# A change to a kernel

A Trainium2 kernel in raw Bass. Each change is traced through the code before it is run; then its result is given, and at the end why.

## The inputs

From the reference program:

~~~python
kernel_name = 'mk_macaron_d1_jaxref_r2_87d737'
~~~

The reference program's inputs, by name, type and shape:

~~~text
L0_attn_x: float32 [2, 4096, 512]
L0_attn_Wq: float32 [512, 512]
L0_attn_Wk: float32 [512, 512]
L0_attn_Wv: float32 [512, 512]
L0_attn_Wo: float32 [512, 512]
L0_attn_bo: float32 [512]
L0_ffn_attn_mask: bool [2048, 2048]
L0_ffn_Wg: float32 [512, 16]
L0_ffn_Wq: float32 [16, 512, 64]
L0_ffn_bq: float32 [16, 64]
L0_ffn_Wkv: float32 [16, 512, 128]
L0_ffn_bkv: float32 [16, 128]
L0_ffn_Wo: float32 [16, 64, 512]
L0_ffn_bo: float32 [512]
L0_ffn_ln_g: float32 [512]
L0_ffn_ln_b: float32 [512]
~~~

## The kernel

This version passes the check below. Parts that the changes do not touch are left out, as marked.

~~~python
from contextlib import ExitStack
import concourse.bass as bass
from concourse import mybir
P = 128
BATCH, LEN, E = 2, 4096, 512
H, D = 16, 32
QUADS = P // D
GROUPS = E // P
C = 128
CHUNKS = LEN // C
DA = D + 1
TOK = BATCH * C
EPS = 1e-5
X_UP = 64.0
TOP = 2.0 ** 14
SUM_DOWN = 2.0 ** -27
V_SCALE = 2.0 ** -11
ATTN_UP = 2.0 ** 15
# ... lines 19 to 25 left out
HI, LO = 0, 1
PASSES = ((HI, HI), (HI, LO), (LO, HI))
SLOTS = 4
STACK = 3 * D
# ... lines 30 to 33 left out
class Signal:
    def __init__(self, sem, per, by=1, base=0):
        self.sem, self.per, self.by, self.base = sem, per, by, base
    def upto(self, i, k=0):
        return self.sem, self.at(i, k)
    def at(self, i, k=0):
        return i * (self.per * self.by) + (self.base + self.by * (k + 1))
def build(nc, x, Wq, Wk, Wv, Wo, attn_bo, ln_g, ln_b, out):
    with ExitStack() as ctx:
        def sb(name, shape, dt=F32):
            return ctx.enter_context(nc.sbuf_tensor(name, shape, dt))
# ... lines 45 to 48 left out
        def sig(name, per, by=1, base=0):
            return Signal(sem(name), per, by, base)
# ... lines 51 to 53 left out
        gain = sb("gain", [P, E])
        shift = sb("shift", [P, E])
        obias = sb("obias", [P, E])
        neg_half = sb("neg_half", [P, BATCH])
        ones_row = sb("ones_row", [1, P])
        norm_max = sb("norm_max", [1, 4])
        wT = [sb(f"wT{m}", [P, 2, GROUPS, E], F16) for m in range(4)]
# ... lines 61 to 70 left out
        out_scale = sb("out_scale", [P, 1])
        X = sb("X", [P, 2, BATCH, E])
        X1 = sb("X1", [P, BATCH, E])
        X1BO = sb("X1BO", [P, 2, BATCH, E])
# ... lines 75 to 79 left out
        stat2 = sb("stat2", [P, BATCH, 2])
        var0 = sb("var0", [P, BATCH])
        var1 = sb("var1", [P, BATCH])
        var2 = sb("var2", [P, BATCH])
        rstd0 = sb("rstd0", [P, BATCH])
        rstd1 = sb("rstd1", [P, BATCH])
        rstd2 = sb("rstd2", [P, BATCH])
# ... lines 87 to 89 left out
        XT = sb("XT", [P, 2, GROUPS, TOK], F16)
        PHI = sb("PHI", [P, 4, E])
        QN = sb("QN", [P, BATCH, H, SLOTS, D], F16)
        QS = [sb(f"QS{p}", [P, H, TOK], F16) for p in range(2)]
        KS = [sb(f"KS{p}", [P, H, TOK], F16) for p in range(2)]
        KN = [sb(f"KN{p}", [P, BATCH, H, SLOTS, D], F16) for p in range(2)]
        VN = [sb(f"VN{p}", [P, BATCH, 2, H, DA], F16) for p in range(2)]
        AM = sb("AM", [P, 4, E])
        A = sb("A", [P, BATCH, 2, GROUPS, E], F16)
        wnat = [A[:, m].rearrange("p f g q -> p (f g q)").bitcast(F32).rearrange("p (c e) -> p c e", c=GROUPS)
                for m in range(2)]
        wnat += [QS[m][:].rearrange("p h t -> p (h t)").bitcast(F32).rearrange("p (c e) -> p c e", c=GROUPS)
                 for m in range(2)]
        S = sb("S", [P, BATCH, 2, WIDTH])
        SC_HI = sb("SC_HI", [P, BATCH, 2, WIDTH], F16)
        SS = sb("SS", [P, BATCH, 2, WIDTH], F16)
        DEN = sb("DEN", [P, BATCH, 2, H // 2])
        RDEN = sb("RDEN", [P, BATCH, 2, H // 2])
        ATTN = sb("ATTN", [P, BATCH, 2, E], F16)
        AT = sb("AT", [P, BATCH, 2, E], F16)
# ... lines 110 to 115 stand in the diff
        PJ = [PJ2[:, i] for i in range(2)]
        SC = [ps(f"SC{i}") for i in range(2)]
        AV2 = ps("AV", (P, 2, E))
        w_loaded = [sem(f"w_loaded{m}") for m in range(4)]
# ... lines 120 to 141 left out
        stat2_raw, stat2_done = sig("stat2_raw", 2), sig("stat2_done", 2)
        var0_done, var1_done, var2_done = sig("var0_done", 1), sig("var1_done", 1), sig("var2_done", 1)
        neg_mean_done, offset1_done = sig("neg_mean_done", 1), sig("offset1_done", 1)
        rstd0_done, rstd1_done, rstd2_done = sig("rstd0_done", 1), sig("rstd1_done", 1), sig("rstd2_done", 1)
        x1bo_done = sig("x1bo_done", 1)
        g0_done, g2_done = sig("g0_done", 2), sig("g2_done", 2)
        x_gained, x1_done, xn_done = sig("x_gained", 2), sig("x1_done", 2), sig("xn_done", 2)
        x_hi, x_lo = sig("x_hi", 2), sig("x_lo", 2)
        q_filled, q_exp, q_relu = sig("q_filled", 2), sig("q_exp", 2), sig("q_relu", 2)
        q_phi, q_hi, q_lo, q_spread = sig("q_phi", 2), sig("q_hi", 2), sig("q_lo", 2), sig("q_spread", 2)
        k_filled, k_exp, k_relu = sig("k_filled", 2), sig("k_exp", 2), sig("k_relu", 2)
        k_phi, k_hi, k_lo, k_spread = sig("k_phi", 2), sig("k_hi", 2), sig("k_lo", 2), sig("k_spread", 2)
        v_filled, v_hi, v_lo = sig("v_filled", 2), sig("v_hi", 2), sig("v_lo", 2)
        x_turned = [sig(f"x_turned{b}", 1, 16) for b in range(BATCH)]
        q_turned = [sig(f"q_turned{b}", 1, 16) for b in range(BATCH)]
        k_turned = [sig(f"k_turned{b}", 1, 16) for b in range(BATCH)]
        attn_turned = [sig(f"attn_turned{b}", 1, 16) for b in range(BATCH)]
        sc_filled, sc_masked = sig("sc_filled", 8), sig("sc_masked", 4)
        sc_copied, sc_cut = sig("sc_copied", 4), sig("sc_cut", 4)
        a_hi, a_lo = sig("a_hi", 8), sig("a_lo", 8)
        a_lo_last = sig("a_lo_last", 4)
        av_filled, den_done, rden_done, attn_done = (sig("av_filled", 4), sig("den_done", 2),
                                                     sig("rden_done", 2), sig("attn_done", 2))
        st_filled = sig("st_filled", 4)
        s_added, s_hi, s_lo = sig("s_added", 2), sig("s_hi", 2), sig("s_lo", 2)
        attn_hi, attn_lo = sig("attn_hi", 2), sig("attn_lo", 2)
# ... lines 168 to 173 stand in the diff
        NORMS = AV2[:, 0]
        spare = [SC[0], SC[1], AV2[:, 1]]
        W_BANKS = PJ + [spare[k % 3] for k in range(4 * GROUPS - 2)]
        W_REUSE = len(PJ + spare)
        class Step:
# ... lines 179 to 181 left out
            def chunk(self, ahead):
                return self.t * 2 + (self.r + ahead)
            def parity(self, ahead):
                return (self.r + ahead) % 2
            def pair(self, ahead, by):
                return self.t * by + ((self.r + ahead) // 2 + 1) * by
            def has(self, ahead):
                return not self.number or 0 <= self.chunk(ahead) < steps
            def before(self):
                if self.number and self.chunk(0) == -1:
                    return Step(0, steps + 2)
# ... lines 193 to 201 left out
        def pair_wait(eng, sems, st, ahead, by):
            eng.wait_ge(sems[st.parity(ahead)], st.pair(ahead, by))
        passed = {e: sem(f"passed_{e}") for e in ("sp", "pool", "dve", "act")}
# ... lines 205 to 208 left out
        def _(sp):
            def load_x(i):
                sp.dma_start(X[:, i], x[:, i * C:(i + 1) * C, :].rearrange("b p e -> p b e")).then_inc(x_loaded[i], 16)
            load_x(0)
            sp.dma_start(gain[:], ln_g.rearrange("(a n) -> a n", a=1).to_broadcast([P, E])).then_inc(gain_loaded, 16)
            sp.dma_start(shift[:], ln_b.rearrange("(a n) -> a n", a=1).to_broadcast([P, E])).then_inc(shift_loaded, 16)
            def load_w(j):
                m = W_ORDER[j]
                sp.dma_start(wnat[m], weights[m].rearrange("(c p) e -> p c e", p=P)).then_inc(w_loaded[m], 16)
            def load_bias():
                sp.dma_start(obias[:], attn_bo.rearrange("(a n) -> a n", a=1).to_broadcast([P, E])).then_inc(obias_loaded, 16)
# ... lines 220 to 223 left out
            def ops(st):
                s, n, f, back = st.chunk(0), st.chunk(1), st.chunk(2), st.chunk(-1)
                PROJECT, ATTEND, FRONT, FINISH = st.has(1), st.has(0), st.has(2), st.has(-1)
                class Ops:
                    def turn_x(b):
                        if not FRONT:
                            return
                        if PROJECT:
                            sp.wait_ge(*v_filled.upto(n, b))
                            stand(sp, "sp")
                        sp.wait_ge(*x_lo.upto(f, b))
# ... lines 235 to 237 left out
                    def turn_k(b):
                        if not PROJECT:
                            return
                        if FINISH:
                            sp.wait_ge(*sc_filled.upto(back, 4 * b + 3))
                            stand(sp, "sp")
                        sp.wait_ge(*k_lo.upto(n, b))
                        stand(sp, "sp")
                        sp.wait_ge(*k_spread.upto(n, b))
                        stand(sp, "sp")
                        sp.dma_start_transpose(KS[st.parity(1)][:, :, b * C:(b + 1) * C],
                                               KN[st.parity(1)][:, b].rearrange("p h s d -> p (h s d)")).then_inc(k_turned[b].sem, 16)
                    def turn_q(b):
                        if not PROJECT:
                            return
                        if FINISH:
                            sp.wait_ge(*av_filled.upto(back, 2 * b + 1))
                            stand(sp, "sp")
                        else:
                            sp.wait_ge(wT_hi, (4 if ATTEND else 3) * GROUPS)
                        sp.wait_ge(*q_lo.upto(n, b))
                        stand(sp, "sp")
                        sp.wait_ge(*q_spread.upto(n, b))
                        stand(sp, "sp")
                        sp.dma_start_transpose(QS[st.parity(1)][:, :, b * C:(b + 1) * C],
                                               QN[:, b].rearrange("p h s d -> p (h s d)")).then_inc(q_turned[b].sem, 16)
                    def turn_attn(b):
                        if not ATTEND:
                            return
                        if FINISH:
                            sp.wait_ge(*out_filled.upto(back, b))
                            stand(sp, "sp")
                        sp.wait_ge(*attn_lo.upto(s, b))
# ... lines 271 to 276 stand in the diff
                prev.turn_q(0)
                prev.turn_attn(0)
                prev.turn_q(1)
                prev.turn_attn(1)
# ... lines 281 to 298 left out
            run(sp, body)
            def closing():
                fourth, third, second = ops(Step(0, steps - 3)), ops(Step(0, steps - 2)), ops(Step(0, steps - 1))
                fourth.turn_q(0)
                fourth.turn_attn(0)
                fourth.turn_attn(1)
                fourth.turn_x(0)
                fourth.turn_x(1)
                fourth.turn_q(1)
# ... lines 308 to 319 stand in the diff
        def _(pool):
            g = nc.gpsimd
            count = [0]
            def link(ins):
                count[0] += 1
                ins.then_inc(pool_step, 1)
                pool.wait_ge(pool_step, count[0])
            g.memset(neg_half[:], -0.5)
# ... lines 328 to 338 left out
            def ops(st):
                s, n, f, back = st.chunk(0), st.chunk(1), st.chunk(2), st.chunk(-1)
                PROJECT, ATTEND, FRONT, FINISH = st.has(1), st.has(0), st.has(2), st.has(-1)
                class Ops:
                    def x1_bias():
# ... lines 344 to 348 left out
                        if FINISH:
                            pool.wait_ge(*x2_done.upto(back, 1))
                        g.tensor_tensor(X1BO[:, st.parity(1)], X1[:],
                                        obias[:].unsqueeze(1).to_broadcast([P, BATCH, E]), ALU.add).then_inc(x1bo_done.sem, 1)
                    def rstd0_of_x():
# ... lines 354 to 359 left out
                        g.tensor_scalar(var0[:], stat0[:, :, 1], 1.0 + EPS, EPS * EPS, ALU.mult, ALU.add).then_inc(var0_done.sem, 1)
                        pool.wait_ge(*var0_done.upto(f))
                        g.tensor_tensor(rstd0[:], var0[:], neg_half[:], ALU.pow).then_inc(rstd0_done.sem, 1)
                    def rstd1_of_x1():
# ... lines 364 to 370 left out
                        g.tensor_scalar(var1[:], stat1[:, :, 1], 1.0, EPS, ALU.mult, ALU.add).then_inc(var1_done.sem, 1)
                        g.tensor_tensor(neg_mean[:], stat1[:, :, 0], minus_one[:], ALU.mult).then_inc(neg_mean_done.sem, 1)
                        pool.wait_ge(*var1_done.upto(f))
                        g.tensor_tensor(rstd1[:], var1[:], neg_half[:], ALU.pow).then_inc(rstd1_done.sem, 1)
                        pool.wait_ge(*neg_mean_done.upto(f))
                        pool.wait_ge(*rstd1_done.upto(f))
                        g.tensor_tensor(offset1[:], neg_mean[:], rstd1[:], ALU.mult).then_inc(offset1_done.sem, 1)
                    def rstd2_of_x2():
                        if not FINISH:
                            return
                        if st.has(-2):
                            pool.wait_ge(*g2_done.upto(st.chunk(-2), 1))
                        pool.wait_ge(*stat2_done.upto(back, 1))
                        stand(pool, "pool")
# ... lines 385 to 397 stand in the diff
                        k = b * GROUPS + hg
                        pool.wait_ge(*sc_copied.upto(s, k // 2))
                        stand(pool, "pool")
                        am = AM[:, k % 4].rearrange("p (h q) -> p h q", h=QUADS)
                        g.affine_select(out=am, in_=am, compare_op=ALU.is_ge, fill=0.0, base=0,
                                        pattern=[[0, QUADS], [1, C]], channel_multiplier=-1).then_inc(sc_cut.sem, 1)
                    def split_a(b, hg):
                        if not ATTEND:
                            return
                        k = b * GROUPS + hg
# ... lines 408 to 480 left out
            def closing():
                fourth, third, second, last = ops(Step(0, steps - 3)), ops(Step(0, steps - 2)), ops(Step(0, steps - 1)), ops(Step(0, steps))
# ... lines 483 to 495 left out
                third.rstd2_of_x2()
# ... lines 497 to 508 left out
                third.spread_q(1)
                second.split_a(0, 0)
                third.split_s(0)
                second.split_a(0, 2)
# ... lines 513 to 521 stand in the diff
        def _(act):
            a = nc.scalar
            act.wait_ge(consts_done, 1)
            a.activation(spark[:], low_rows[:], ACT.Exp)
# ... lines 526 to 531 left out
            def w_half(j, c):
                m, k = W_ORDER[j], j * GROUPS + c
                act.wait_ge(w_scaled, j + 1)
                act.wait_ge(wT_filled, k + 1)
                a.activation(wT[m][:, HI, c], W_BANKS[k][:], ACT.Copy, scale=w_scale[:, m:m + 1]).then_inc(wT_hi, 1)
            def ops(st):
                s, n, f, back = st.chunk(0), st.chunk(1), st.chunk(2), st.chunk(-1)
                PROJECT, ATTEND, FRONT, FINISH = st.has(1), st.has(0), st.has(2), st.has(-1)
                class Ops:
                    def next_x():
                        if not st.has(4) or (st.number and st.chunk(4) < 2):
                            return
                        act.wait_ge(*x_gained.upto(f, 1))
                        stand(act, "act")
                        start = st.chunk(4) * C
                        a.dma_start(X[:, st.parity(4)], x[:, bass.ds(start, C), :].rearrange("b p e -> p b e")).then_inc(x_loaded[st.parity(4)], 16)
                    def store_y():
                        if not FINISH:
                            return
# ... lines 551 to 569 stand in the diff
                        act.wait_ge(*rstd0_done.upto(f))
                        if not PROJECT:
                            act.wait_ge(gain_scaled, 1)
                        else:
                            act.wait_ge(*x_lo.upto(n, b))
                        a.activation(TP[b][:], gain[:], ACT.Identity, bias=1.0, scale=rstd0[:, b:b + 1]).then_inc(g0_done.sem, 1)
# ... lines 576 to 590 stand in the diff
                            return
                        act.wait_ge(*offset1_done.upto(f))
                        if ATTEND:
                            act.wait_ge(*attn_lo.upto(s, b))
                        a.activation(TP[b][:], X1[:, b], ACT.Identity, bias=offset1[:, b:b + 1],
                                     scale=rstd1[:, b:b + 1]).then_inc(xn_done.sem, 1)
                    def x_half(b):
# ... lines 598 to 602 left out
                        a.activation(XH[:, b, HI], TP[b][:], ACT.Copy, scale=X_UP).then_inc(x_hi.sem, 1)
                    def exp_relu_k(b):
# ... lines 605 to 607 left out
                        if not ATTEND:
# ... lines 609 to 611 left out
                        a.activation(PHI[:, b], PJ[b], ACT.Exp, scale=inv_scale[:, 1:2]).then_inc(k_exp.sem, 1)
                        a.activation(PJ[b], PJ[b], ACT.Relu, scale=inv_scale[:, 1:2]).then_inc(k_relu.sem, 1)
                    def exp_relu_q(b):
# ... lines 615 to 621 left out
                        a.activation(PHI[:, 2 + b], PJ[b], ACT.Exp, scale=inv_scale[:, 0:1]).then_inc(q_exp.sem, 1)
                        a.activation(PJ[b], PJ[b], ACT.Relu, scale=inv_scale[:, 0:1]).then_inc(q_relu.sem, 1)
                    def q_half(b):
# ... lines 625 to 629 left out
                        a.activation(QN[:, b, :, Q_HI:Q_LO], PJ[b].rearrange("p (h d) -> p h d", d=D).unsqueeze(2).to_broadcast([P, H, Q_LO - Q_HI, D]),
                                     ACT.Copy, scale=f_scale[:, 0:1]).then_inc(q_hi.sem, 1)
                    def k_half(b):
# ... lines 633 to 637 left out
                        a.activation(KN[st.parity(1)][:, b, :, K_HI], PHI[:, b].rearrange("p (h d) -> p h d", d=D),
                                     ACT.Copy, scale=f_scale[:, 1:2]).then_inc(k_hi.sem, 1)
                    def copy_scores(b, hg):
# ... lines 641 to 648 left out
                        a.activation(AM[:, k % 4], SC[hg % 2][:], ACT.Copy, scale=SUM_DOWN).then_inc(sc_copied.sem, 1)
# ... lines 650 to 795 left out
            def closing():
                fourth, third, second, last = ops(Step(0, steps - 3)), ops(Step(0, steps - 2)), ops(Step(0, steps - 1)), ops(Step(0, steps))
                fourth.back_scale(1)
# ... lines 799 to 802 left out
                fourth.split_a(1, 2)
                fourth.split_a(1, 3)
                fourth.exp_relu_q(1)
# ... lines 806 to 811 stand in the diff
                fourth.normalise(0)
                fourth.normalise(1)
                fourth.x_half(0)
# ... lines 815 to 818 left out
                third.copy_scores(0, 3)
                third.split_a(0, 0)
                third.split_a(0, 1)
# ... lines 822 to 828 stand in the diff
                third.exp_relu_k(1)
                third.k_half(0)
                third.k_half(1)
# ... lines 832 to 840 left out
                third.split_a(1, 2)
                third.split_a(1, 3)
                third.q_half(1)
# ... lines 844 to 849 stand in the diff
                third.s_half(0)
                third.attn_half(1)
                third.v_half(1)
                third.s_half(1)
                second.split_a(1, 0)
                second.sums(0)
# ... lines 856 to 874 stand in the diff
            v = nc.vector
            count = [0]
            def link(ins):
                count[0] += 1
                ins.then_inc(dve_setup, 1)
# ... lines 880 to 887 left out
            def half_gain():
                dve.wait_ge(gain_loaded, 16)
                v.tensor_scalar(gain[:], gain[:], 0.5, None, ALU.mult).then_inc(gain_scaled, 1)
            def half_shift():
                dve.wait_ge(shift_loaded, 16)
                v.tensor_scalar(shift[:], shift[:], 0.5, None, ALU.mult).then_inc(shift_scaled, 1)
# ... lines 894 to 897 left out
            def top_norm(j):
                dve.wait_ge(norm_turned, j + 1)
                v.tensor_reduce(norm_max[:, j:j + 1], NORMS[0:1, j * P:(j + 1) * P], mybir.AxisListType.X, ALU.max).then_inc(norm_max_done, 1)
            def scale_w(j):
                m = W_ORDER[j]
                at = slice(m, m + 1)
# ... lines 904 to 907 left out
                v.tensor_scalar(w_scale[:, at], rpow2[:, at], TOP / HALF_EXP, None, ALU.mult).then_inc(w_scaled, 1)
                dve.wait_ge(w_scaled, j + 1)
            def scale_rest(j):
                m = W_ORDER[j]
                at = slice(m, m + 1)
                if m < 2:
# ... lines 914 to 916 left out
                    ins = v.tensor_scalar(f_scale[:, at], f_scale[:, at], TOP, None, ALU.mult)
                    if j == 1:
                        link(ins)
                        link(v.tensor_tensor(den_eps[:], f_scale[:, 0:1], f_scale[:, 1:2], ALU.mult))
                        ins = v.tensor_scalar(den_eps[:], den_eps[:], SUM_DOWN * ATTN_UP, EPS, ALU.mult, ALU.mult)
                    ins.then_inc(scales_done, 1)
# ... lines 923 to 927 left out
            def w_low(j, c):
                m, k = W_ORDER[j], j * GROUPS + c
                dve.wait_ge(wT_hi, k + 1)
                v.scalar_tensor_tensor(wT[m][:, LO, c], W_BANKS[k][:], w_scale[:, m:m + 1], wT[m][:, HI, c],
                                       ALU.mult, ALU.subtract).then_inc(wT_lo, 1)
            def ops(st):
                s, n, f, back = st.chunk(0), st.chunk(1), st.chunk(2), st.chunk(-1)
                PROJECT, ATTEND, FRONT, FINISH = st.has(1), st.has(0), st.has(2), st.has(-1)
                class Ops:
# ... lines 937 to 1014 left out
                    def phi_q(b):
# ... lines 1016 to 1018 left out
                        v.scalar_tensor_tensor(PJ[b], PHI[:, 2 + b], 1.0, PJ[b],
                                               ALU.min, ALU.add).then_inc(q_phi.sem, 1)
                    def low_q(b):
# ... lines 1022 to 1024 left out
                        v.scalar_tensor_tensor(QN[:, b, :, Q_LO], PJ[b].rearrange("p (h d) -> p h d", d=D), f_scale[:, 0:1],
                                               QN[:, b, :, Q_HI], ALU.mult, ALU.subtract).then_inc(q_lo.sem, 1)
                    def phi_k(b):
# ... lines 1028 to 1030 left out
                        v.scalar_tensor_tensor(PHI[:, b], PHI[:, b], 1.0, PJ[b],
                                               ALU.min, ALU.add).then_inc(k_phi.sem, 1)
                    def low_k(b):
# ... lines 1034 to 1036 left out
                        v.scalar_tensor_tensor(KN[st.parity(1)][:, b, :, K_LO], PHI[:, b].rearrange("p (h d) -> p h d", d=D), f_scale[:, 1:2],
                                               KN[st.parity(1)][:, b, :, K_HI], ALU.mult, ALU.subtract).then_inc(k_lo.sem, 1)
                    def low_v(b):
# ... lines 1040 to 1042 left out
                        v.scalar_tensor_tensor(VN[st.parity(1)][:, b, LO, :, 0:D], PJ[b].rearrange("p (h d) -> p h d", h=H),
                                               V_SCALE, VN[st.parity(1)][:, b, HI, :, 0:D],
                                               ALU.mult, ALU.subtract).then_inc(v_lo.sem, 1)
# ... lines 1046 to 1052 left out
                    def quotient(b):
# ... lines 1054 to 1056 left out
                        if FINISH and PROJECT:
                            dve.wait_ge(*y_done.upto(back, b))
                        elif PROJECT:
                            dve.wait_ge(*x1_done.upto(f, b))
                        else:
                            dve.wait_ge(*sc_masked.upto(s, BATCH * GROUPS - 1))
                        av = AV2[:, :, 0:WIDTH].rearrange("p f (h d) -> p f h d", d=DA)
                        v.tensor_tensor((TP if PROJECT else SC)[b][:].rearrange("p (f h d) -> p f h d", f=2, d=D), av[:, :, :, 0:D],
                                        RDEN[:, b].unsqueeze(3).to_broadcast([P, 2, H // 2, D]),
                                        ALU.mult).then_inc(attn_done.sem, 1)
                    def add_s(b):
                        if not (ATTEND and PROJECT):
# ... lines 1069 to 1073 left out
                        v.scalar_tensor_tensor(S[:, b], AV2[:, :, 0:WIDTH], SUM_DOWN, S[:, b],
                                               ALU.mult, ALU.add).then_inc(s_added.sem, 1)
                    def attn_low(b):
                        if not ATTEND:
                            return
                        dve.wait_ge(*attn_hi.upto(s, b))
                        v.scalar_tensor_tensor(ATTN[:, b, LO], (TP if PROJECT else SC)[b][:], ATTN_UP, ATTN[:, b, HI],
                                               ALU.mult, ALU.subtract).then_inc(attn_lo.sem, 1)
                    def add_out(b):
                        if not ATTEND:
                            return
                        dve.wait_ge(*out_filled.upto(s, b))
                        if b == 0:
# ... lines 1087 to 1092 stand in the diff
                        if not ATTEND:
                            return
                        dve.wait_ge(*x2_done.upto(s, b))
                        if FINISH:
                            dve.wait_ge(*stat2_done.upto(back, b))
                        v.bn_stats(raw2[:, b], X2[:, b]).then_inc(stat2_raw.sem, 1)
                    def out_mean(b):
                        if not ATTEND:
                            return
                        if FINISH and b == 0:
                            dve.wait_ge(*y_done.upto(back, 1))
                            dve.wait_ge(*var2_done.upto(back))
                        dve.wait_ge(*stat2_raw.upto(s, b))
                        stand(dve, "dve")
                        v.bn_aggr(stat2[:, b], raw2[:, b]).then_inc(stat2_done.sem, 1)
                    def back_gain(b):
                        if not FINISH:
                            return
                        dve.wait_ge(*stat2_done.upto(back, b))
# ... lines 1112 to 1128 stand in the diff
                        dve.wait_ge(*x2_gained.upto(back, b))
                        if b == 0 and st.has(-2):
                            dve.wait_ge(*y_stored.upto(st.chunk(-2)))
                        v.scalar_tensor_tensor(Y[:, b], TP[b][:], stat2[:, b, 0:1], shift[:],
                                               ALU.add, ALU.add).then_inc(y_done.sem, 1)
                return Ops
            def body(st):
                now, prev = ops(st), ops(st.before())
                prev.back_y(0)
# ... lines 1138 to 1146 left out
                prev.attn_low(0)
# ... lines 1148 to 1275 left out
            def closing():
                fourth, third, second, last = ops(Step(0, steps - 3)), ops(Step(0, steps - 2)), ops(Step(0, steps - 1)), ops(Step(0, steps))
# ... lines 1278 to 1322 left out
                third.back_y(1)
# ... lines 1324 to 1334 left out
                third.attn_low(1)
# ... lines 1336 to 1338 left out
                second.mask(1, 2)
                second.mask(1, 3)
                second.split_a(1, 1)
# ... lines 1342 to 1373 stand in the diff
            t_ = nc.tensor
            pe.wait_ge(consts_done, 1)
            def w_turn(j, c):
                m, k = W_ORDER[j], j * GROUPS + c
# ... lines 1378 to 1380 left out
                for o in range(GROUPS):
                    ins = t_.transpose(W_BANKS[k][:, o * P:(o + 1) * P],
                                       wnat[m][:, o, c * P:(c + 1) * P], ident[:])
                ins.then_inc(wT_filled, 1)
            def turn_norm(j):
                m = W_ORDER[j]
                pe.wait_ge(norm2_done, j + 1)
                t_.transpose(NORMS[0:1, j * P:(j + 1) * P], norm2[:, m:m + 1], ident[:]).then_inc(norm_turned, 1)
            def spread_norm(j):
                pe.wait_ge(norm_max_done, j + 1)
                t_.matmul(NORMS[:, j * P:j * P + 1], ones_row[:], norm_max[:, j:j + 1], start=True, stop=True).then_inc(norm_spread, 1)
            def ops(st):
                s, n, f, back = st.chunk(0), st.chunk(1), st.chunk(2), st.chunk(-1)
                PROJECT, ATTEND, FRONT, FINISH = st.has(1), st.has(0), st.has(2), st.has(-1)
                cur = st.parity(0)
                def project(m_, b, filled):
                    todo = [(c, w, m) for c in range(GROUPS) for w, m in PASSES]
                    for c, w, m in todo:
                        ins = t_.matmul(PJ[b], XT[:, w, c, b * C:(b + 1) * C], wT[m_][:, m, c, :],
                                        start=(c, w, m) == todo[0], stop=(c, w, m) == todo[-1])
                    ins.then_inc(filled.sem, 1)
                class Ops:
                    def project_q(b):
                        if not PROJECT:
                            return
                        if not ATTEND:
                            pe.wait_ge(wT_lo, 2 * GROUPS)
                        pe.wait_ge(*k_phi.upto(n, b))
                        project(0, b, q_filled)
                    def project_k(b):
                        if not PROJECT:
                            return
                        if not ATTEND:
                            pe.wait_ge(wT_lo, GROUPS)
                        pe.wait_ge(*x_turned[b].upto(n))
                        if FINISH:
                            pe.wait_ge(*x2_done.upto(back, b))
# ... lines 1418 to 1420 left out
                    def project_v(b):
                        if not PROJECT:
                            return
                        if not ATTEND:
                            pe.wait_ge(wT_lo, 3 * GROUPS)
                        pe.wait_ge(*q_lo.upto(n, b))
                        project(2, b, v_filled)
                    def scores(b, hg):
# ... lines 1429 to 1431 left out
                        if hg == 0:
                            if not FINISH:
                                pe.wait_ge(wT_lo, 4 * GROUPS)
# ... lines 1435 to 1443 left out
                        for h in range(QUADS):
                            head = hg * QUADS + h
                            ins = t_.matmul(SC[hg % 2][:, h * C:(h + 1) * C], KS[cur][0:STACK, head, b * C:(b + 1) * C],
                                            QS[cur][0:STACK, head, b * C:(b + 1) * C], start=True, stop=True)
                        ins.then_inc(sc_filled.sem, 1)
                    def attend(b, hf):
                        if not ATTEND:
                            return
                        if PROJECT:
                            pe.wait_ge(*a_lo.upto(s, b * GROUPS + 2 * hf + 1))
# ... lines 1454 to 1464 left out
                        for j in range(H // 2):
# ... lines 1466 to 1470 left out
                            for w, m in PASSES:
                                ins = t_.matmul(to, A[:, b, w, hg, h * C:(h + 1) * C], VN[cur][:, b, m, head, :],
                                                start=False, stop=(w, m) == PASSES[-1])
                        ins.then_inc(av_filled.sem, 1)
                    def update(b, hf):
                        if not (ATTEND and PROJECT):
                            return
                        pe.wait_ge(*attn_done.upto(s, b))
                        for j in range(H // 2):
                            head = hf * (H // 2) + j
                            stack = KN[cur][:, b, head].rearrange("p s d -> p (s d)")
                            for m in (HI, LO):
                                ins = t_.matmul(AV2[:, hf, j * DA:(j + 1) * DA], stack, VN[cur][:, b, m, head, :],
                                                start=m == HI, stop=m == LO)
                        ins.then_inc(st_filled.sem, 1)
                    def project_out(b):
                        if not ATTEND:
                            return
                        pe.wait_ge(*attn_turned[b].upto(s))
                        if PROJECT:
                            pe.wait_ge(*v_lo.upto(n, b))
                        else:
                            pe.wait_ge(*x2_done.upto(back, b))
# ... lines 1494 to 1499 stand in the diff
            def body(st):
                now, prev = ops(st), ops(st.before())
                prev.scores(1, 3)
# ... lines 1503 to 1506 left out
                prev.project_v(0)
                prev.attend(1, 0)
                prev.attend(1, 1)
                prev.project_v(1)
                now.scores(0, 0)
                now.scores(0, 1)
                prev.project_out(0)
# ... lines 1514 to 1570 left out
            def closing():
                fourth, third, second = ops(Step(0, steps - 3)), ops(Step(0, steps - 2)), ops(Step(0, steps - 1))
                fourth.scores(1, 3)
                fourth.attend(0, 1)
                fourth.project_q(1)
                fourth.update(0, 0)
                fourth.update(0, 1)
# ... lines 1578 to 1586 stand in the diff
                third.scores(0, 3)
                fourth.project_out(0)
                fourth.project_out(1)
                third.project_k(0)
# ... lines 1591 to 1601 left out
                third.project_v(0)
# ... lines 1603 to 1608 left out
                third.project_v(1)
# ... lines 1610 to 1615 left out
                second.attend(0, 1)
                second.scores(1, 3)
                third.project_out(0)
                second.attend(1, 0)
# ... lines 1620 to 1626 stand in the diff
def kernel(**inputs):
    import numpy as _np
    import concourse.bacc as _bacc
# ... lines 1630 to 1644 left out
~~~

## The check

Each version is built for the chip and then run in the instruction-level simulator with its race detector on. The run must end, and the outputs must be finite and agree with the reference within bounds. A version can fail by a data race, a semaphore race, a deadlock, NaN or inf, wrong values, a read of memory that it has not written, or a refusal by the build. The simulator fills memory that was never written with NaN and refuses most reads of bytes that still belong to an earlier tile.

## Change 1, to the kernel above

~~~diff
--- before.py
+++ after.py
@@ -110,6 +110,7 @@
         X2 = sb("X2", [P, BATCH, E])
         Y = sb("Y", [P, BATCH, E])
         raw2 = sb("raw2", [P, BATCH, 6])
+        raw2_part = sb("raw2_part", [P, 2, 6])
         wsq = AM
         TP = [ps(f"TP{i}") for i in range(2)]
         PJ2 = ps("PJ", (P, 2, E))
@@ -168,6 +169,8 @@
         out_filled, x2_done = sig("out_filled", 2), sig("x2_done", 2)
         x2_gained, y_done = sig("x2_gained", 2), sig("y_done", 2)
         y_stored = sig("y_stored", 1, 16)
+        x2_shifted, u_scaled, y_summed = sig("x2_shifted", 2), sig("u_scaled", 2), sig("y_summed", 2)
+        var2_tile, rstd2_tile, y_last = sig("var2_tile", 2), sig("rstd2_tile", 2), sig("y_last", 2)
         steps = CHUNKS
         weights = (Wq, Wk, Wv, Wo)
         W_ORDER = (1, 0, 2, 3)
@@ -271,6 +274,9 @@
                         stand(sp, "sp")
                         sp.dma_start_transpose(AT[:, b].rearrange("p f (c t) -> p (f c) t", t=C),
                                                ATTN[:, b].rearrange("p f e -> p (f e)")).then_inc(attn_turned[b].sem, 16)
+                    def store_tile(b):
+                        sp.wait_ge(*y_summed.upto(0, b))
+                        sp.dma_start(out[b, bass.ds(back * C, C), :], Y[:, b]).then_inc(y_stored.sem, 16)
                 return Ops
             def body(st):
                 now, prev = ops(st), ops(st.before())
@@ -308,12 +314,14 @@
                 fourth.turn_k(1)
                 third.turn_k(0)
                 third.turn_q(0)
-                third.turn_attn(0)
                 third.turn_k(1)
                 third.turn_q(1)
+                third.turn_attn(0)
                 third.turn_attn(1)
                 second.turn_attn(0)
                 second.turn_attn(1)
+                second.store_tile(0)
+                second.store_tile(1)
             closing()
             sp.wait_ge(y_stored.sem, y_stored.at(steps - 1, 2))
         @block.gpsimd
@@ -385,13 +393,24 @@
                         g.tensor_scalar(var2[:], stat2[:, :, 1], 1.0 + EPS, EPS * EPS, ALU.mult, ALU.add).then_inc(var2_done.sem, 1)
                         pool.wait_ge(*var2_done.upto(back))
                         g.tensor_tensor(rstd2[:], var2[:], neg_half[:], ALU.pow).then_inc(rstd2_done.sem, 1)
+                    def x2_shift(b):
+                        pool.wait_ge(*x_gained.upto(back, b))
+                        pool.wait_ge(*x2_done.upto(back, b if ATTEND else 2 * b))
+                        g.tensor_tensor(X[:, st.parity(-1), b], X2[:, b], shift[:], ALU.add).then_inc(x2_shifted.sem, 1)
                     def rstd2_of_tile(b):
-                        if b == 0 and st.has(-2):
+                        end = back - (steps - 2)
+                        if ATTEND:
                             pool.wait_ge(*g2_done.upto(st.chunk(-2), 1))
+                        else:
+                            pool.wait_ge(*u_scaled.upto(0, b))
                         pool.wait_ge(*stat2_done.upto(back, b))
-                        g.tensor_scalar(var2[:, b:b + 1], stat2[:, b, 1:2], 1.0 + EPS, EPS * EPS, ALU.mult, ALU.add).then_inc(var2_done.sem, 1)
-                        pool.wait_ge(*var2_done.upto(back, b))
-                        g.tensor_tensor(rstd2[:, b:b + 1], var2[:, b:b + 1], neg_half[:, b:b + 1], ALU.pow).then_inc(rstd2_done.sem, 1)
+                        g.tensor_scalar(var2[:, b:b + 1], stat2[:, b, 1:2], 1.0 + EPS, EPS * EPS, ALU.mult, ALU.add).then_inc(var2_tile.sem, 1)
+                        pool.wait_ge(*var2_tile.upto(end, b))
+                        g.tensor_tensor(rstd2[:, b:b + 1], var2[:, b:b + 1], neg_half[:, b:b + 1], ALU.pow).then_inc(rstd2_tile.sem, 1)
+                    def sum_y(b):
+                        pool.wait_ge(*u_scaled.upto(0, b))
+                        pool.wait_ge(*x2_shifted.upto(0, b))
+                        g.tensor_tensor(Y[:, b], Y[:, b], X[:, st.parity(-1), b], ALU.add).then_inc(y_summed.sem, 1)
                     def cut(b, hg):
                         if not (ATTEND and PROJECT):
                             return
@@ -513,9 +532,16 @@
                 third.split_s(1)
                 second.split_a(1, 0)
                 second.split_a(1, 2)
-                second.rstd2_of_x2()
                 third.x1_bias()
+                second.x2_shift(0)
+                second.rstd2_of_tile(0)
+                second.x2_shift(1)
+                second.rstd2_of_tile(1)
+                second.sum_y(0)
+                second.sum_y(1)
+                last.x2_shift(0)
                 last.rstd2_of_tile(0)
+                last.x2_shift(1)
                 last.rstd2_of_tile(1)
             closing()
         @block.scalar
@@ -551,19 +577,14 @@
                         act.wait_ge(*y_done.upto(back, 1))
                         stand(act, "act")
                         a.dma_start(out[:, bass.ds(back * C, C), :].rearrange("b p e -> p b e"), Y[:]).then_inc(y_stored.sem, 16)
-                    def back_scale_part(h):
-                        half = slice(h * E // 2, (h + 1) * E // 2)
-                        act.wait_ge(*rstd2_done.upto(back, 1))
-                        act.wait_ge(*attn_lo.upto(back, 1))
-                        act.wait_ge(*y_done.upto(st.chunk(-2), 1))
-                        a.activation((TP[1], SC[0])[h][:, half], gain[:, half], ACT.Identity, bias=1.0, scale=rstd2[:, 1:2]).then_inc(g2_done.sem, 1)
-                    def store_part(h):
-                        half = slice(h * E // 2, (h + 1) * E // 2)
-                        act.wait_ge(*y_done.upto(back, 1 + h))
-                        a.dma_start(out[1, bass.ds(back * C, C), half], Y[:, 1, half]).then_inc(y_stored.sem, 16)
-                    def store_tile(b):
-                        act.wait_ge(*y_done.upto(back, b))
-                        a.dma_start(out[b, bass.ds(back * C, C), :], Y[:, b]).then_inc(y_stored.sem, 16)
+                    def scale_u(b):
+                        act.wait_ge(*x2_gained.upto(back, b))
+                        act.wait_ge(*rstd2_tile.upto(0, b))
+                        act.wait_ge(*y_stored.upto(st.chunk(-2)))
+                        a.activation(Y[:, b], TP[b][:], ACT.Copy, scale=rstd2[:, b:b + 1]).then_inc(u_scaled.sem, 1)
+                    def store_last(b):
+                        act.wait_ge(*y_last.upto(0, b))
+                        a.dma_start(out[b, bass.ds(back * C, C), :], X[:, st.parity(-1), b]).then_inc(y_stored.sem, 16)
                     def front_scale(b):
                         if not FRONT:
                             return
@@ -576,15 +597,11 @@
                     def back_scale(b):
                         if not FINISH:
                             return
-                        act.wait_ge(*rstd2_done.upto(back, 0 if ATTEND else b))
+                        act.wait_ge(*rstd2_done.upto(back))
                         if FRONT:
                             act.wait_ge(*x1_done.upto(f, b))
-                        elif PROJECT:
+                        else:
                             act.wait_ge(*x_lo.upto(n, b))
-                        else:
-                            act.wait_ge(*attn_lo.upto(back, b))
-                            if not ATTEND:
-                                act.wait_ge(*y_done.upto(st.chunk(-2), b))
                         a.activation(TP[b][:], gain[:], ACT.Identity, bias=1.0, scale=rstd2[:, b:b + 1]).then_inc(g2_done.sem, 1)
                     def normalise(b):
                         if not FRONT:
@@ -806,6 +823,7 @@
                 fourth.attn_half(0)
                 fourth.q_half(1)
                 fourth.v_half(0)
+                fourth.store_y()
                 fourth.sums(1)
                 fourth.k_half(1)
                 fourth.attn_half(1)
@@ -822,7 +840,6 @@
                 third.split_a(0, 2)
                 fourth.s_half(1)
                 third.split_a(0, 3)
-                fourth.store_y()
                 third.exp_relu_k(0)
                 third.back_scale(0)
                 third.back_scale(1)
@@ -844,6 +861,7 @@
                 second.split_a(0, 0)
                 second.split_a(0, 1)
                 third.sums(1)
+                third.store_y()
                 third.v_half(0)
                 second.split_a(0, 2)
                 second.split_a(0, 3)
@@ -856,19 +874,13 @@
                 second.split_a(1, 1)
                 second.split_a(1, 2)
                 second.split_a(1, 3)
-                third.store_y()
                 second.attn_half(0)
                 second.sums(1)
                 second.attn_half(1)
-                second.back_scale(0)
-                second.back_scale(1)
-                second.store_y()
-                last.back_scale(0)
-                last.back_scale_part(0)
-                last.back_scale_part(1)
-                last.store_tile(0)
-                last.store_part(0)
-                last.store_part(1)
+                second.scale_u(0)
+                second.scale_u(1)
+                last.store_last(0)
+                last.store_last(1)
             closing()
         @block.vector
         def _(dve):
@@ -1087,6 +1099,8 @@
                             dve.wait_ge(*x1bo_done.upto(s))
                         if FINISH:
                             dve.wait_ge(*x2_gained.upto(back, b))
+                            if not PROJECT:
+                                dve.wait_ge(*x2_shifted.upto(0, b))
                         v.scalar_tensor_tensor(X2[:, b], PJ[b], out_scale[:], X1BO[:, st.parity(0), b],
                                                ALU.mult, ALU.add).then_inc(x2_done.sem, 1)
                     def out_stats(b):
@@ -1112,17 +1126,35 @@
                         dve.wait_ge(*g2_done.upto(back, b))
                         v.scalar_tensor_tensor(TP[b][:], X2[:, b], stat2[:, b, 0:1], TP[b][:],
                                                ALU.subtract, ALU.mult).then_inc(x2_gained.sem, 1)
-                    def back_gain_part(h):
+                    def add_out_part(h):
                         half = slice(h * E // 2, (h + 1) * E // 2)
-                        dve.wait_ge(*stat2_done.upto(back, 1))
-                        dve.wait_ge(*g2_done.upto(back, 1 + h))
-                        v.scalar_tensor_tensor((TP[1], SC[0])[h][:, half], X2[:, 1, half], stat2[:, 1, 0:1], (TP[1], SC[0])[h][:, half],
+                        dve.wait_ge(*out_filled.upto(s, 1 + h))
+                        dve.wait_ge(*x1bo_done.upto(s))
+                        dve.wait_ge(*x2_gained.upto(back, 1))
+                        dve.wait_ge(*x2_shifted.upto(0, 1))
+                        v.scalar_tensor_tensor(X2[:, 1, half], (PJ[1], SC[0])[h][:, half], out_scale[:], X1BO[:, st.parity(0), 1, half],
+                                               ALU.mult, ALU.add).then_inc(x2_done.sem, 1)
+                    def out_stats_part(h):
+                        half = slice(h * E // 2, (h + 1) * E // 2)
+                        dve.wait_ge(*x2_done.upto(s, 1 + h))
+                        v.bn_stats(raw2_part[:, h], X2[:, 1, half]).then_inc(stat2_raw.sem, 1)
+                    def out_mean_tile(b):
+                        dve.wait_ge(*stat2_raw.upto(s, 2 * b))
+                        dve.wait_ge(*x2_gained.upto(back, b))
+                        dve.wait_ge(*var2_tile.upto(0, b))
+                        v.bn_aggr(stat2[:, b], raw2_part[:] if b else raw2[:, 0]).then_inc(stat2_done.sem, 1)
+                    def gain_u(b):
+                        dve.wait_ge(*stat2_done.upto(back, b))
+                        if not ATTEND:
+                            dve.wait_ge(*u_scaled.upto(0, b))
+                        v.scalar_tensor_tensor(TP[b][:], X2[:, b], stat2[:, b, 0:1], gain[:],
                                                ALU.subtract, ALU.mult).then_inc(x2_gained.sem, 1)
-                    def back_y_part(h):
-                        half = slice(h * E // 2, (h + 1) * E // 2)
-                        dve.wait_ge(*x2_gained.upto(back, 1 + h))
-                        v.scalar_tensor_tensor(Y[:, 1, half], (TP[1], SC[0])[h][:, half], stat2[:, 1, 0:1], shift[:, half],
-                                               ALU.add, ALU.add).then_inc(y_done.sem, 1)
+                    def last_y(b):
+                        dve.wait_ge(*x2_gained.upto(back, b))
+                        dve.wait_ge(*x2_shifted.upto(1, b))
+                        dve.wait_ge(*rstd2_tile.upto(1, b))
+                        at = X[:, st.parity(-1), b]
+                        v.scalar_tensor_tensor(at, TP[b][:], rstd2[:, b:b + 1], at, ALU.mult, ALU.add).then_inc(y_last.sem, 1)
                     def back_y(b):
                         if not FINISH:
                             return
@@ -1342,32 +1374,30 @@
                 second.reciprocals(0)
                 second.quotient(0)
                 second.split_a(1, 3)
+                second.attn_low(0)
                 third.add_out(0)
-                second.attn_low(0)
+                third.out_stats(0)
+                third.out_mean(0)
                 second.reciprocals(1)
                 second.quotient(1)
-                third.out_stats(0)
+                second.gain_u(0)
                 second.attn_low(1)
                 third.add_out(1)
                 third.out_stats(1)
-                third.out_mean(0)
                 third.out_mean(1)
-                second.back_gain(0)
-                second.back_gain(1)
-                second.back_y(0)
-                second.back_y(1)
+                second.gain_u(1)
                 second.add_out(0)
                 second.out_stats(0)
-                second.add_out(1)
-                second.out_mean(0)
-                second.out_stats(1)
-                second.out_mean(1)
-                last.back_gain(0)
-                last.back_gain_part(0)
-                last.back_gain_part(1)
-                last.back_y(0)
-                last.back_y_part(0)
-                last.back_y_part(1)
+                second.out_mean_tile(0)
+                second.add_out_part(0)
+                second.out_stats_part(0)
+                last.gain_u(0)
+                second.add_out_part(1)
+                second.out_stats_part(1)
+                second.out_mean_tile(1)
+                last.gain_u(1)
+                last.last_y(0)
+                last.last_y(1)
             closing()
         @block.tensor
         def _(pe):
@@ -1494,6 +1524,15 @@
                         todo = [(c, w, m) for c in range(GROUPS) for w, m in PASSES]
                         for c, w, m in todo:
                             ins = t_.matmul(PJ[b], AT[:, b, w, c * C:(c + 1) * C], wT[3][:, m, c, :],
+                                            start=(c, w, m) == todo[0], stop=(c, w, m) == todo[-1])
+                        ins.then_inc(out_filled.sem, 1)
+                    def project_out_part(b, h):
+                        half = slice(h * E // 2, (h + 1) * E // 2)
+                        pe.wait_ge(*attn_turned[b].upto(s))
+                        pe.wait_ge(*x2_done.upto(back, b))
+                        todo = [(c, w, m) for c in range(GROUPS) for w, m in PASSES]
+                        for c, w, m in todo:
+                            ins = t_.matmul((PJ[1], SC[0])[h][:, half], AT[:, b, w, c * C:(c + 1) * C], wT[3][:, m, c, half],
                                             start=(c, w, m) == todo[0], stop=(c, w, m) == todo[-1])
                         ins.then_inc(out_filled.sem, 1)
                 return Ops
@@ -1578,9 +1617,9 @@
                 fourth.project_v(0)
                 fourth.attend(1, 0)
                 fourth.attend(1, 1)
-                fourth.project_v(1)
                 third.scores(0, 0)
                 third.scores(0, 1)
+                fourth.project_v(1)
                 fourth.update(1, 0)
                 fourth.update(1, 1)
                 third.scores(0, 2)
@@ -1620,7 +1659,8 @@
                 second.attend(1, 1)
                 third.project_out(1)
                 second.project_out(0)
-                second.project_out(1)
+                second.project_out_part(1, 0)
+                second.project_out_part(1, 1)
             closing()
 _INS = ['L0_attn_x', 'L0_attn_Wq', 'L0_attn_Wk', 'L0_attn_Wv', 'L0_attn_Wo', 'L0_attn_bo', 'L0_ffn_ln_g', 'L0_ffn_ln_b']
 _OUTS = [((BATCH, LEN, E), 'float32')]
~~~

### Trace

1. Hunks in order.
- New SBUF `raw2_part` [P,2,6]; new signals `x2_shifted`, `u_scaled`, `y_summed`, `var2_tile`, `rstd2_tile`, `y_last`, each per 2.
- SP: new `store_tile` (Y to `out`, `y_stored`); `third.turn_attn(0)` moved behind `turn_q(1)`; two stores appended.
- Pool: `x2_shift` writes `X[:, parity(-1), b]`; `rstd2_of_tile` gets new semaphores; `sum_y` writes Y; closing order changed.
- ACT: part helpers replaced by `scale_u` (TP to Y) and `store_last` (X to `out`); `back_scale` waits simplified; two `store_y` moved earlier.
- DVE: extra wait in `add_out`; new `add_out_part`, `out_stats_part`, `out_mean_tile`, `gain_u`, `last_y`; closing order changed.
- PE: `project_out_part` into halves of PJ[1] and SC[0]; `fourth.project_v(1)` moved behind two `scores`.

2. Numbers. steps = 32. third: s=30, back=29. second: s=31, back=30, parity(-1)=0, ATTEND and FINISH only. last: s=32, back=31, parity(-1)=1, no ATTEND. A per-2 signal gives `at(i,k)` = 2i+k+1.

3. `y_stored` counts. `store_y` for chunks 0..29 gives 480. `scale_u` waits `upto(29)` = 29·16+16 = 480. SP's `store_tile` needs `y_summed`, which follows `scale_u`, so only the first 30 stores can make 480. The stores `fourth.store_y` and `third.store_y` stay apart because `back_y` waits on `y_stored`. Four more stores give 544, and the final wait `at(31,2)` = 496+48 = 544. No wait falls on an intermediate value.

4. `x2_done`. Chunk 30 gives 61, 62. `add_out(0)` of chunk 31 gives 63, the parts 64 and 65. `x2_shift` for second waits 61, 62. For last it waits `upto(31,0)` = 63 and `upto(31,2)` = 65, so both halves are covered. `out_stats_part` waits 64, 65. `out_filled` is 63, 64, 65, matched by `upto(31,1+h)`. `stat2_raw` is 63, 64, 65, and `out_mean_tile` waits 63 and 65. `stat2_done` ends at 63, 64, matched by `upto(31,b)`.

5. Is X free for `x2_shift`? The wait `x_gained.upto(back,b)` is 61/62 for slot 0 and 63/64 for slot 1, the chunks last loaded there. `next_x` uses the same signal to release an X slot. The reader code of X is left out. The last loads are consumed before `x_gained`.

6. X2 reuse. Chunk 31's `add_out(0)` overwrites X2[:,0], which Pool reads. The line `dve.wait_ge(*x2_shifted.upto(0, b))` closes it, and `x2_gained.upto(back,b)` covers `gain_u`. `add_out_part` waits `x2_shifted` 2 and `x2_gained` 62. The `bn_stats` read of chunk 30 lies behind `stat2_done`, which `gain_u` waited for.

7. TP[b] at `second.gain_u(b)`. It writes TP[b] with only `stat2_done.upto(30,b)`. The earlier reader on ACT is `attn_half` of chunk 30, whose body is left out; `third.attn_low(b)` waited `attn_hi` and itself reads TP[b]. The removed `back_scale` branch waited `attn_lo.upto(back,b)`. Is that order kept? The chain is `attn_lo`(30,b), SP `turn_attn`, `attn_turned`, `project_out`, `out_filled`, `add_out`, `x2_done`, `out_stats`, `out_mean`, `stat2_done`. It is kept through semaphores. For chunk 31, `quotient` and `attn_low` use SC because PROJECT is false, so TP is not touched. `last.gain_u` waits `u_scaled`, so ACT has finished its read. `last_y` waits `x2_gained` 63/64.

8. PSUM banks. `scale_u(0)` reads TP[0] while DVE may write TP[1]; these are separate tensors. `add_out_part(0)` reads PJ[1][:,0:256] while PE writes SC[0][:,256:512], another bank. The Trainium skill, "PSUM — Partial Sum Buffer", states that collisions go by bank × quadrant; these banks differ. Is SC[0] free when PE writes it? SC[0] held chunk 31's quotient for b=0, read by `attn_half(0)` and `attn_low(0)`. `second.project_out(0)` waits `attn_turned[0].upto(31)`, which follows `attn_lo`(31,0), and it precedes the parts on PE. PJ[1] is released by `x2_done.upto(30,1)` = 62. Each part opens with `start=True`, and only the written half is read. The output is 256 columns within one bank.

9. stat2, var2, rstd2.
- `third.out_mean(0)` waits `y_done` and `var2_done` of chunk 29, as before.
- `second.rstd2_of_tile` waits `g2_done.upto(29,1)` = 60, the last reads of rstd2. var2's earlier reader, `rstd2_of_x2` of chunk 29, precedes `g2_done`.
- With end=0, `var2_tile` waits are 1, 2; with end=1 they are 3, 4.
- `last.rstd2_of_tile` waits `u_scaled`, so `scale_u` has read rstd2.
- `out_mean_tile` overwrites stat2[:,b] after `x2_gained` 61/62 and `var2_tile` 1/2, covering both readers.
- raw2[:,0] is rewritten by `out_stats(0)` behind `x2_done` 63, which follows `x2_gained` 61 and thus `stat2_done` 61.

10. Y and X tails. `sum_y` waits `u_scaled` and `x2_shifted`; `store_tile` waits `y_summed`. `last_y` waits `x2_shifted` 3/4 and `rstd2_tile` 3/4; `store_last` waits `y_last`. Slot 0 and slot 1 are distinct, so `sum_y` and the last `x2_shift` do not meet. Output rows are 30·128 and 31·128.

11. Arithmetic. The old form is (X2−m)(gain·rstd+1)+m+shift = X2+shift+(X2−m)·gain·rstd. The new form is (X2+shift)+rstd·(X2−m)·gain, which is the same. `bn_aggr` takes two six-value records for equal halves of 256, both written before `stat2_raw` 65. Each new DVE instruction has at most one PSUM input, Pool touches only SBUF, and the ACT Copy with a pointer scale has fp32 operands.

12. `back_scale` after simplification runs only for steps up to third. Third has PROJECT and not FRONT, so it takes the `x_lo` branch as before, and k=0 is unchanged.

13. Deadlock, Pool against DVE. `x2_shift(0)` needs `third.add_out(0)`; `rstd2_of_tile(0)` needs `third.out_mean(0)`; neither needs those Pool steps. `third.x1_bias` now precedes them, and `second.add_out(0)` needs it. `sum_y` needs `scale_u`, which needs `gain_u(0/1)`; both come before `second.add_out(0)`. `out_mean_tile(b)` needs `var2_tile` 1/2, already issued. ACT's `scale_u` follows `attn_half(1)`, and `second.attn_low(1)` needs only that. `last.gain_u(0)` needs `u_scaled` 1, which is reachable.

14. Deadlock from reorders.
- DVE `third.add_out(0)` now precedes `reciprocals(1)`. PE issues `third.project_out(0)` before `attend(1,0)`, so it is met.
- `third.out_mean(0)` needs `third.back_y(1)`, which is earlier.
- ACT `third.store_y` waits `y_done.upto(29,1)` ahead of `third.v_half(0)`. `back_y(1)` follows `back_scale`, which ACT has issued, but the DVE lines ahead of `third.back_y(1)` are left out. The same holds for `fourth.store_y`.
- SP `turn_q(1)` needs `av_filled.upto(29,3)` and `q_lo`(31,1), ahead of `third.turn_attn(0)`. PE's `third.project_out(0)` is far later than `project_v(1)`, which waits on that `q_lo`. The `turn_k(1)` inputs come earlier still.
- PE `third.scores(0,0..1)` ahead of `fourth.project_v(1)` needs `third.turn_q(0)` of the prior step; in the SP list `fourth.turn_q(0)` precedes `turn_x`, which waits `v_filled`. No cycle shows, though the waits in `scores` are left out.

15. Weighing. No printed line shows a fault. The riskiest new access is `second.gain_u(b)` writing TP[b] without a direct `attn_lo` wait; it is closed by `dve.wait_ge(*stat2_done.upto(back, b))` through the chain in step 7. The residual risk is a cycle through the moved `store_y` calls. The forecast is a pass.

Verdict before the run: it passes the check (chance of passing: 77 in 100).

### Result

The version passed the check.

## Why change 1 passed

A near version failed with a data race:

~~~text
PsumBankConflict: PSUM bank conflict (core 0): DVE READ(PJ) and the earlier PE WRITE(PJ) both use PSUM bank 3, partitions 0-31, and nothing orders them: the earlier instruction is PE instruction #10260 and engine DVE is only synchronized with PE instructions through #10248.
Prior Instruction I-8035 :  PE Matmult out=[dt.float32@PJ_set+768:[[1024, 128], [1, 256]]] in=[dt.float16@wT3_set+1792:[[4096, 128], [1, 256]], dt.float16@AT_set+1920:[[2048, 128], [1, 128]]] start_tensor_calc=False stop_tensor_calc=True tile_size=(128, 128) tile_position=(0, 0)  update:S[out_filled]++1
[cut]
~~~

From that version to this one:

~~~diff
--- before.py
+++ after.py
@@ -1133,5 +1133,5 @@
                         dve.wait_ge(*x2_gained.upto(back, 1))
                         dve.wait_ge(*x2_shifted.upto(0, 1))
-                        v.scalar_tensor_tensor(X2[:, 1, half], PJ[1][:, half], out_scale[:], X1BO[:, st.parity(0), 1, half],
+                        v.scalar_tensor_tensor(X2[:, 1, half], (PJ[1], SC[0])[h][:, half], out_scale[:], X1BO[:, st.parity(0), 1, half],
                                                ALU.mult, ALU.add).then_inc(x2_done.sem, 1)
                     def out_stats_part(h):
@@ -1533,5 +1533,5 @@
                         todo = [(c, w, m) for c in range(GROUPS) for w, m in PASSES]
                         for c, w, m in todo:
-                            ins = t_.matmul(PJ[b][:, half], AT[:, b, w, c * C:(c + 1) * C], wT[3][:, m, c, half],
+                            ins = t_.matmul((PJ[1], SC[0])[h][:, half], AT[:, b, w, c * C:(c + 1) * C], wT[3][:, m, c, half],
                                             start=(c, w, m) == todo[0], stop=(c, w, m) == todo[-1])
                         ins.then_inc(out_filled.sem, 1)
~~~

The new split of the last output projection is the tightest place. `project_out_part(1, 0)` and `project_out_part(1, 1)` each increment `out_filled`, to 64 and 65. `add_out_part(0)` waits only `out_filled.upto(s, 1 + h)` = 64. So VectorE reads the first half while TensorE may still be writing the second.

The deciding rule comes from the Trainium skill, "PSUM — Partial Sum Buffer": two engines on one bank × quadrant collide even at disjoint columns. The selection `(PJ[1], SC[0])[h][:, half]`, in both the matmul and `add_out_part`, puts the second half in another bank. SC[0] is free by then. Its readers finish before `attn_lo` for b=0, and that gates `attn_turned[0]`, which `second.project_out(0)` waits for ahead of the parts.

The near version wrote `PJ[b][:, half]` and read `PJ[1][:, half]`, so both halves shared one bank. Its message names I-8035, a matmul of 256 columns at `PJ_set+768` (512 + 256, the second half of PJ[1]) that updates `out_filled`. The DVE read is likely `add_out_part(0)`: it is synchronized only through #10248, 12 instructions before #10260, which matches one part's 4 × 3 matmuls. In the kernel before the change, `add_out` waited for the whole-bank `project_out`. The simulator pass is not a chip run.

The trace in hindsight. Step 8 decided it: it placed the read in PJ[1][:,0:256] and the concurrent write in SC[0][:,256:512], cited the bank × quadrant rule, and showed SC[0] free through `attn_turned[0]`. The near version failed at exactly this place. Step 14 has two false details, and neither touches the result. `third.add_out(0)` already preceded `reciprocals(1)` before the change; it was `third.out_stats(0)` and `third.out_mean(0)` that moved ahead of it. `third.scores(0, 0)` and `third.scores(0, 1)` read chunk 30, which `fourth.turn_q(0)` turns; `third.turn_q(0)` turns chunk 31. Steps 5 and 7 rested on left-out lines (the readers of X, the body of `attn_half`), as did step 14 (the DVE order before `back_y(1)`, the waits in `scores`). Step 15 ranked the `gain_u` write to TP[b] riskiest, though the bank split was the nearer danger. The run ended, which settles the doubt about a cycle through the moved `store_y` calls and `project_v(1)` in the simulator.

To carry over. When a matmul output is split into column halves so that a reader can start after the first half's increment, check that the second half is written to a different PSUM bank, or only after that read; with nothing to order them, accesses to disjoint columns on the same partitions of one bank still collide. Then check that the borrowed bank's last readers are ordered before the new write.
